# A change to a kernel

A Trainium2 kernel in Tile for eight cores. Each change is traced through the code before it is run; then its result is given, and at the end why.

## The inputs

From the reference program:

~~~python
kernel_name = 'mk_seq_postln_d2_jaxref_r8_a2d4ea'
~~~

The reference program's inputs, by name, type and shape, before any split over the cores:

~~~text
L0_attn_x: bfloat16 [8, 256, 256]
L0_attn_W_in: bfloat16 [1024, 256]
L0_attn_conv_w: bfloat16 [512, 1, 4]
L0_attn_conv_b: bfloat16 [512]
L0_attn_W_out: bfloat16 [256, 512]
L0_attn_W_mlp1: bfloat16 [1024, 256]
L0_attn_W_mlp2: bfloat16 [256, 1024]
L0_ffn_gate_w: bfloat16 [32, 256]
L0_ffn_Wg: bfloat16 [32, 256, 96]
L0_ffn_Wu: bfloat16 [32, 256, 96]
L0_ffn_Wd: bfloat16 [32, 96, 256]
L0_ffn_cWg: bfloat16 [16, 256, 128]
L0_ffn_cWu: bfloat16 [16, 256, 128]
L0_ffn_cWd: bfloat16 [16, 128, 256]
L1_attn_Wq: bfloat16 [256, 2048]
L1_attn_bq: bfloat16 [2048]
L1_attn_Wk: bfloat16 [256, 512]
L1_attn_bk: bfloat16 [512]
L1_attn_Wv: bfloat16 [256, 512]
L1_attn_bv: bfloat16 [512]
L1_attn_Wo: bfloat16 [2048, 256]
L1_attn_bo: bfloat16 [256]
L1_ffn_gate_weight: bfloat16 [16, 256]
L1_ffn_gate_up_weights: bfloat16 [16, 352, 256]
L1_ffn_down_weights: bfloat16 [16, 256, 176]
L1_ffn_shared_gate_up: bfloat16 [704, 256]
L1_ffn_shared_down: bfloat16 [256, 352]
~~~

## The kernel

This version passes the check below. Parts that the changes do not touch are left out, as marked.

~~~python
import contextlib
import concourse.bass as bass
import concourse.tile as tile
from concourse import mybir
F32 = mybir.dt.float32
F16 = mybir.dt.float16
BF16 = mybir.dt.bfloat16
ACT = mybir.ActivationFunctionType
ALU = mybir.AluOpType
AX = mybir.AxisListType
ENG = mybir.EngineType
PSUM = bass.MemoryType.PSUM
CHIP = [list(range(8))]
HALF = (slice(0, 128), slice(128, 256))
# ... lines 15 to 26 left out
class _K:
    def __init__(self, tc, ins, outs):
        self.tc, self.nc, self.ins, self.outs = tc, tc.nc, ins, outs
    def run(self):
        tc = self.tc
        with contextlib.ExitStack() as st:
            self.const = st.enter_context(tc.tile_pool(name="const", bufs=1))
            self.wt = st.enter_context(tc.tile_pool(name="wt", bufs=1))
# ... lines 35 to 41 stand in the diff
            self.loads()
            self.stage_a()
# ... lines 44 to 51 stand in the diff
        nc, ins, const, wt, act = self.nc, self.ins, self.const, self.wt, self.act
        nc.scalar.preload_act_table(ACT.Silu)
        x2 = const.tile([128, 2, 256], BF16, name="x")
        nc.sync.dma_start(out=x2[:], in_=ins["L0_attn_x"][0].rearrange("(t p) d -> p t d", t=2))
        self.x = [x2[:, t, :] for t in range(2)]
        wa = wt.tile([128, 7168], BF16, tag="wa", name="wa")
        self.w_in = wa[:, 0:2048].rearrange("p (k e) -> p k e", k=2)
        self.w_out = wa[:, 2048:3072].rearrange("p (k e) -> p k e", k=4)
        self.w_m1 = wa[:, 3072:5120].rearrange("p (k e) -> p k e", k=2)
        self.w_m2 = wa[:, 5120:7168].rearrange("p (k e) -> p k e", k=8)
        for q in range(2):
            nc.sync.dma_start_transpose(out=self.w_in[:, :, q * 512:(q + 1) * 512],
                                        in_=ins["L0_attn_W_in"][q * 512:(q + 1) * 512, :])
        nc.sync.dma_start_transpose(out=self.w_out, in_=ins["L0_attn_W_out"][:, :])
        nc.sync.dma_start_transpose(out=self.w_m1, in_=ins["L0_attn_W_mlp1"][:, :])
        nc.sync.dma_start_transpose(out=self.w_m2, in_=ins["L0_attn_W_mlp2"][:, :])
        self.idh = const.tile([128, 128], F16, name="idh")
        self.idb = const.tile([128, 128], BF16, name="idb")
        self.id2 = const.tile([128, 2, 128], F16, name="id2")
        self.mhalf = const.tile([128, 2], F32, name="mhalf")
        rows = const.tile([32, 128], BF16, name="rows")
# ... lines 73 to 79 stand in the diff
        for t in (self.idb, self.idh):
            nc.vector.memset(t[:], 1.0)
            nc.gpsimd.affine_select(out=t[:], in_=t[:], pattern=[[-1, 128]], compare_op=ALU.is_equal,
                                    fill=0.0, base=0, channel_multiplier=1)
        for t in range(2):
            nc.gpsimd.tensor_copy(self.id2[:, t, :], self.idh[:])
        nc.scalar.dma_start(out=cw16[:], in_=ins["L0_attn_conv_w"].rearrange("(j p) o c -> p j (o c)", p=128))
        nc.gpsimd.dma_start(out=rows[0:4, :], in_=ins["L0_attn_conv_b"].rearrange("(j p) -> j p", p=128))
        stg = act.tile([128, 10240], BF16, tag="cwb", name="stg")
        rawB = stg[:, 0:1536].rearrange("p (a c) -> p a c", a=4)
        self.mineB = [act.tile([128, n, 4, 128], BF16, name=f"mineB{q}") for q, n in enumerate((1, 2, 2))]
        for gu, nw in enumerate(("L0_ffn_Wg", "L0_ffn_Wu")):
            for k in range(2):
                nc.sync.dma_start(out=rawB[:, gu * 2 + k, :].rearrange("p (e i) -> p e i", e=4),
                                  in_=ins[nw][:, k * 128:(k + 1) * 128, :].rearrange("e p i -> p e i"))
        for gu, ns in enumerate(("L0_ffn_cWg", "L0_ffn_cWu")):
            for c in range(2):
                nc.sync.dma_start(out=self.mineB[2][:, c, gu * 2:gu * 2 + 2, :],
                                  in_=ins[ns][c].rearrange("(k p) i -> p k i", k=2))
        self.rawB, self.small = rawB, (rows, cw16, g0, g1)
    def loads_d(self):
        nc, ins, wt, act = self.nc, self.ins, self.wt, self.act
# ... lines 102 to 104 left out
        for dst, src in ((self.rawD, ins["L1_ffn_gate_up_weights"].rearrange("e r h -> (e r) h")),
                         (self.rawS, ins["L1_ffn_shared_gate_up"])):
            nc.sync.dma_start(out=dst[:, 0:5, :], in_=src[0:640, :].rearrange("(c p) h -> p c h", p=128))
            nc.sync.dma_start(out=dst[0:64, 5, :], in_=src[640:704, :])
        dn = self.dn = raw[0:32, 3072:6272]
        dsrc = ins["L1_ffn_down_weights"].rearrange("e h i -> h e i")
# ... lines 111 to 113 left out
        nc.sync.dma_start(out=dn[:, 2816:3168], in_=ins["L1_ffn_shared_down"][:, :])
# ... lines 115 to 137 left out
        ps = bank()
# ... lines 139 to 142 left out
    def diags(self, js, eng):
# ... lines 144 to 146 left out
        for j in js:
            for c in range(4):
                dst, w = self.diag[j // 2][:, j % 2, c, :], self.conv_w[:, j, c:c + 1]
# ... lines 150 to 153 left out
    def smalls1(self):
        nc, const = self.nc, self.const
        rows, cw16, g0, g1 = self.small
        ps = self.ptr.tile([128, 1024], BF16, tag="trp", name="trp")
        nc.tensor.transpose(ps[:, 0:32], rows[:], self.idb[0:32, 0:32])
        self.vecs = const.tile([128, 32], F32, name="vecs")
        nc.vector.tensor_copy(self.vecs[:], ps[:, 0:32])
    def smalls2(self):
        nc, const, ins = self.nc, self.const, self.ins
        rows, cw16, g0, g1 = self.small
        self.gw0 = const.tile([128, 2, 32], BF16, name="gw0")
        self.gw1 = const.tile([128, 2, 16], BF16, name="gw1")
        ps = self.ptr.tile([128, 1024], BF16, tag="trp", name="trp")
# ... lines 167 to 171 left out
        self.qscale = float(1.0 / (128.0 ** 0.5))
        self.bqs = const.tile([128, 16], F32, name="bqs")
        nc.vector.tensor_scalar(self.bqs[:], self.vecs[:, 4:20], self.qscale, None, op0=ALU.mult)
    def gather_b(self):
        nc, wt = self.nc, self.wt
        def pack(n, q):
            return lambda: nc.gpsimd.tensor_copy(self.mineB[n][:, q - n], self.rawB[:, :, q * 128:(q + 1) * 128])
        self.Bt = [wt.tile([128, 8, n, 4, 128], BF16, tag=f"b{q}", name=f"B{q}") for q, n in enumerate((1, 2, 2))]
        self.send(self.Bt, self.mineB, ["p n a i -> p (n a i)"] * 3, ["p r n a i -> p r (n a i)"] * 3, ["R p f -> S p R f"] * 3,
                  [(pack(0, 0),), (pack(1, 1), pack(1, 2)), ()])
    def gather_d(self):
# ... lines 183 to 186 left out
        self.send([self.D, self.Dr, self.wdT], [self.mineD, self.mineDr, self.mineWd],
                  ["p e k g i -> p (e k g i)", "p k g e i -> p (k g) (e i)", "p j h -> p (j h)"],
                  ["p r e a i -> p r (e a i)", "p a r i -> p a r i", "p r f -> p r f"],
                  ["R p f -> S p R f", "R p a i -> S p a R i", "R p f -> S p R f"], [()] * 3)
    def send(self, dst, src, spat, dpat, pats, prep):
        with self.tc.collective(replica_groups=CHIP, shared_outs=[d[:] for d in dst], sems=len(dst)) as cc:
            incs = []
            for sem, d, s, sp, dp, p, pre in zip(cc.sems, dst, src, spat, dpat, pats, prep):
                for f in pre:
                    f()
                incs.append(cc.remote_dma_broadcast_einops(d[:].rearrange(dp), s[:].rearrange(sp), remote_sem=sem, repeat=p))
            for sem, inc, d in zip(cc.sems, incs, dst):
                cc.wait_inc(sem, inc, acquire=[d[:]])
    def loads_b2(self):
        nc, ins, wt = self.nc, self.ins, self.wt
# ... lines 202 to 205 left out
        nc.sync.dma_start(out=self.wd[:], in_=ins["L0_ffn_Wd"].rearrange("e i h -> (e i) h").rearrange("(j p) h -> p j h", p=128))
        nc.sync.dma_start(out=self.cwd[:], in_=ins["L0_ffn_cWd"].rearrange("e p h -> p e h"))
    def loads_c(self):
        nc, ins, wt = self.nc, self.ins, self.wt
        self.wk = wt.tile([128, 2, 512], BF16, name="wk")
        self.wv = wt.tile([128, 2, 512], BF16, name="wv")
        self.wq = wt.tile([128, 2, 2048], BF16, name="wq")
        self.wo = wt.tile([128, 16, 256], BF16, name="wo")
        nc.sync.dma_start(out=self.bv[:], in_=ins["L1_attn_bv"].rearrange("(o d) -> o d", o=1).to_broadcast([128, 512]))
        for w, nm in ((self.wk, "Wk"), (self.wv, "Wv"), (self.wq, "Wq")):
            nc.sync.dma_start(out=w[:], in_=ins["L1_attn_" + nm].rearrange("(p k) c -> p k c", k=2))
        nc.sync.dma_start(out=self.wo[:], in_=ins["L1_attn_Wo"].rearrange("(h p) c -> p h c", p=128))
    def trans(self, src16, dst, t, inter=False, eng=None):
        nc = self.nc
        ps = self.ptr.tile([128, 2, 128], F16, tag="trp", name="trh")
        for k in range(2):
            s = src16.rearrange("t (p k) -> t k p", k=2)[:, k, :] if inter else src16[:, k * 128:(k + 1) * 128]
            nc.tensor.transpose(ps[:, k, :], s, self.idh[:])
        if eng is nc.scalar:
# ... lines 225 to 241 stand in the diff
        v = tmp.tile([128, 1], F32, name="rs_v")
# ... lines 243 to 269 stand in the diff
        ss = tmp.tile([128, 2], F32, name="ss")
        sq0, sq1 = (tmp.tile([128, 256], F32, tag="x2", name="sq") for _ in range(2))
        nc.vector.scalar_tensor_tensor(sq0[:], self.x[0], 1.0, self.x[0], op0=ALU.mult, op1=ALU.mult, accum_out=ss[:, 0:1])
        nc.scalar.activation(sq1[:], self.x[1], ACT.Square, accum_out=ss[:, 1:2])
        rows, cw16, g0, g1 = self.small
        ins = self.ins
        self.conv_w = self.const.tile([128, 4, 4], F32, name="conv_w")
        nc.vector.tensor_copy(self.conv_w[:], cw16[:])
        nc.scalar.dma_start(out=rows[20:24, :], in_=ins["L1_attn_bk"].rearrange("(j p) -> j p", p=128))
        v = tmp.tile([128, 2], F32, name="rx_v")
        nc.vector.tensor_scalar(v[:], ss[:], 1e-24, 1.0 / 256, op0=ALU.max, op1=ALU.mult)
        rx = tmp.tile([128, 2], F32, name="rx")
        nc.gpsimd.tensor_tensor(rx[:], v[:], self.mhalf[:], op=ALU.pow)
        hi = [tmp.tile([128, 256], F16, name="h_hi") for t in range(2)]
        lo = [tmp.tile([128, 256], F16, name="h_lo") for t in range(2)]
        for t in range(2):
            nc.vector.tensor_scalar(hi[t][:], self.x[t], rx[:, t:t + 1], None, op0=ALU.mult)
        for t in range(2):
            nc.vector.scalar_tensor_tensor(lo[t][:], self.x[t], rx[:, t:t + 1], hi[t][:], op0=ALU.mult, op1=ALU.subtract)
        self.diags((1,), nc.gpsimd)
        self.diags((3,), nc.scalar)
        for t in range(2):
            self.trans(hi[t][:], hT[0], t, eng=nc.scalar)
        self.diags((2,), nc.vector)
        nc.scalar.dma_start(out=rows[4:20, :], in_=ins["L1_attn_bq"].rearrange("(j p) -> j p", p=128))
        for t in range(2):
            self.trans(lo[t][:], hT[1], t)
        self.diags((0,), nc.vector)
        def proj(dst, e0):
            for p in range(2):
                for k in range(2):
                    self.mm(dst, self.w_in[:, k, e0:e0 + 128], hT[p][:, k, :], p + k == 0, p + k == 2)
        xp = {}
        xh = self.wt.tile([128, 2, 4, 260], F16, tag="wq", name="xh")
        nc.gpsimd.memset(xh[:, :, :, 0:4], 0.0)
        def split(b):
            for j in (2 * b, 2 * b + 1):
                nc.scalar.copy(xh[:, 0, j, 4:260], xp[b][:, j % 2, :])
                nc.vector.tensor_tensor(xh[:, 1, j, 4:260], xp[b][:, j % 2, :], xh[:, 0, j, 4:260], op=ALU.subtract)
        def conv(b):
            cv = self.mm4("cv")
            for j in (2 * b, 2 * b + 1):
                n = 0
                for p in range(2):
                    for c in range(4):
                        self.mm(cv[:, j % 2, :], self.diag[j // 2][:, j % 2, c, :], xh[:, p, j, c + 1:c + 257], n == 0, n == 7)
                        n += 1
            return cv
        szx = self.wt.tile([128, 2, 4, 256], F32, tag="wo", name="szx")
        sz, sx = szx[:, 0], szx[:, 1]
        yf = [act.tile([128, 256], F32, tag=f"oT{j}", name=f"yf{j}") for j in range(4)]
        ys = [act.tile([128, 2, 256], F16, tag=f"oT{4 + j}", name=f"ys{j}") for j in range(4)]
        def gate(b, cv, z):
            js = slice(2 * b, 2 * b + 2)
            nc.scalar.activation(sz[:, js, :], z[:], ACT.Silu)
            for j in (2 * b, 2 * b + 1):
                nc.scalar.activation(sx[:, j, :], cv[:, j % 2, :], ACT.Silu, bias=self.vecs[:, j:j + 1])
            for j in (2 * b, 2 * b + 1):
                nc.vector.tensor_tensor(ys[j][:, 0, :], sx[:, j, :], sz[:, j, :], op=ALU.mult)
                nc.vector.tensor_tensor(yf[j][:], sx[:, j, :], sz[:, j, :], op=ALU.mult)
                nc.vector.tensor_tensor(ys[j][:, 1, :], yf[j][:], ys[j][:, 0, :], op=ALU.subtract)
        for b in (1, 0):
            xp[b] = self.mm4("xp")
# ... lines 333 to 336 left out
        za = self.mm4("za")
        for q in range(2):
            proj(za[:, q, :], 512 + (2 + q) * 128)
        split(0)
        cva = conv(1)
        zb = self.mm4("zb")
        for q in range(2):
            proj(zb[:, q, :], 512 + q * 128)
        cvb = conv(0)
        gate(1, cva, za)
# ... lines 347 to 353 stand in the diff
        po = [self.pacc.tile([128, 256], F32, tag="acc_ps", name="po") for _ in range(2)]
        n = 0
        for j in (2, 3, 0, 1):
            for y in range(2):
                for t in range(2):
                    self.mm(po[t][:], ys[j][:, y, HALF[t]], self.w_out[:, j, :], n == 0, n == 7)
                n += 1
        x1 = [act.tile([128, 256], F32, tag=f"xB{t}", name=f"x1_{t}") for t in range(2)]
        xx1 = [act.tile([128, 256], F32, tag=f"V{t}", name=f"xx1_{t}") for t in range(2)]
        h2 = [tmp.tile([128, 256], F16, tag="h_hi", name="h2") for t in range(2)]
        for t in range(2):
            nc.vector.tensor_tensor(h2[t][:], po[t][:], self.x[t], op=ALU.add)
        for t in range(2):
            self.trans(h2[t][:], h2T, t, eng=(nc.vector, nc.scalar)[t])
        for t in range(2):
            nc.vector.tensor_tensor(x1[t][:], po[t][:], self.x[t], op=ALU.add)
        ss2 = tmp.tile([128, 2], F32, name="ss2")
        for t in range(2):
            nc.gpsimd.tensor_tensor(xx1[t][:], x1[t][:], self.x[t], op=ALU.add)
            sq = tmp.tile([128, 256], F32, tag="x2", name="sq")
            nc.scalar.activation(sq[:], x1[t][:], ACT.Square, accum_out=ss2[:, t:t + 1])
# ... lines 375 to 381 stand in the diff
                        self.mm(ps[:, q, :], self.w_m1[:, k, e0:e0 + 128], h2T[:, k, HALF[t]], k == 0, k == 1)
                if b:
                    nc.scalar.activation(rl[t][:, 4 * b:4 * b + 4, :], ps[:], ACT.Relu)
                else:
                    nc.vector.tensor_scalar(rl[t][:, 0:4, :], ps[:], 0.0, None, op0=ALU.max)
        v2 = tmp.tile([128, 2], F32, name="rx_v")
        nc.vector.tensor_scalar(v2[:], ss2[:], 1e-24, 1.0 / 256, op0=ALU.max, op1=ALU.mult)
# ... lines 389 to 406 stand in the diff
            n = 0
            for src in srcs:
                for k in range(2):
                    self.mm(lg[:, t, 0:E], src[:, k, HALF[t]], gw[:, k, :], n == 0, n == 2 * len(srcs) - 1)
                    n += 1
        return lg
    def route_1(self, lg, E):
        nc, tmp = self.nc, self.tmp
        m8 = tmp.tile([128, 2, 8], F32, name="m8")
        nb = tmp.tile([128, 2], F32, name="nb")
        for t in range(2):
            nc.vector.max(m8[:, t, :], lg[:, t, 0:E])
        nc.vector.tensor_scalar(nb[:], m8[:, :, 0], -0.5, None, op0=ALU.mult)
        th = tmp.tile([128, 2, E], F32, name="th")
# ... lines 421 to 431 stand in the diff
        if renorm:
            nc.vector.scalar_tensor_tensor(ex[:], th[:], 1.0, den[:], op0=ALU.add, op1=ALU.mult)
        for t in range(2):
            if not renorm:
                nc.vector.scalar_tensor_tensor(ex[:, t], th[:, t], 1.0, den[:, t], op0=ALU.add, op1=ALU.mult, accum_out=sm[:, t:t + 1])
            nc.vector.scalar_tensor_tensor(mk[:, t], lg[:, t, 0:E], m8[:, t, 3:4], ex[:, t], op0=ALU.is_ge, op1=ALU.mult,
                                           **(dict(accum_out=sm[:, t:t + 1]) if renorm else {}))
        rs = tmp.tile([128, 2], F32, name="rsum")
        nc.vector.reciprocal(rs[:], sm[:])
        return mk, rs
    def route_t(self, cwh, n, dst):
        nc = self.nc
        ps = self.ptr.tile([48, 256], F16, tag="trp", name="cwp")
        for t in range(2):
            nc.tensor.transpose(ps[0:n, HALF[t]], cwh[:, t, 0:n], self.idh[:])
        nc.vector.tensor_copy(dst, ps[0:n, :])
    def gu_alloc(self, jj):
        g, u = self.mm4("g"), self.mm4("u")
        return g, u
    def gu_mm(self, jj, w, gu, col, xT, ts):
        for i, dst in enumerate(gu):
            for q in range(w):
                for k in range(2):
                    self.mm(dst[:, q, ts], col(jj * 2 + q, i, k), xT[:, k, ts], k == 0, k == 1)
    def gu_act(self, jj, w, gu, name):
        nc = self.nc
        sg = self.tmp.tile([128, 2, 256], F16, tag="PT", name="sg", bufs=3)
        nc.scalar.activation(sg[:, 0:w], gu[0][:, 0:w], ACT.Silu)
        at = self.act.tile([128, 2, 256], F16, tag=f"a{jj}", name=f"{name}{jj}")
        nc.vector.tensor_tensor(at[:, 0:w], sg[:, 0:w], gu[1][:, 0:w], op=ALU.mult)
        return at
    def ffn(self, ntile, ncw, col, xT, name, route, cwb_of, first_mult, per):
        nc = self.nc
        npair = (ntile + 1) // 2
        a, done = [], 0
        ncp = (ncw + 1) // 2
        def mult(upto):
            nonlocal done
# ... lines 470 to 476 stand in the diff
        for t in range(2):
            self.gu_mm(0, 2, g0, col, xT, HALF[t])
            self.gu_mm(1, 2, g1, col, xT, HALF[t])
        for jj in range(npair):
            w = min(2, ntile - 2 * jj)
            if jj < 2:
                gu = (g0, g1)[jj]
            else:
                gu = self.gu_alloc(jj)
                self.gu_mm(jj, w, gu, col, xT, full)
            a.append(self.gu_act(jj, w, gu, name))
            if jj in route:
                route[jj]()
            if jj >= first_mult:
# ... lines 491 to 511 stand in the diff
            nc.vector.tensor_tensor(sp[:], pair[:, :, :, 0], pair[:, :, :, 1], op=ALU.add)
            for t in range(2):
                nc.vector.tensor_scalar(cwh[:, t, 0:32], mk[:, t], rs[:, t:t + 1], None, op0=ALU.mult)
                nc.vector.tensor_scalar(cwh[:, t, 32:48].rearrange("p (c r) -> p r c", c=2), sp[:, t].rearrange("p (r c) -> p r c", c=2),
                                        rs[:, t:t + 1], 0.05, op0=ALU.mult, op1=ALU.mult)
            S["cwh"] = cwh
        def r2():
            cwT = act.tile([48, 256], F16, name="cwT")
            self.route_t(S["cwh"], 48, cwT[:])
            cwd_ = self.dram.tile([48, 256], F16, name="cwdram")
            nc.sync.dma_start(out=cwd_[:], in_=cwT[:])
            cwb = act.tile([128, 40, 256], F16, tag="cwb", name="cwb")
            big = cwd_[0:32].rearrange("(m f) t -> f m t", f=4)
            dst = cwb[:, 0:24, :].rearrange("p (r m) t -> p r m t", r=3)
            for r, p0, p1, f in ((0, 0, 96, 0), (0, 96, 128, 1), (1, 0, 64, 1), (1, 64, 128, 2), (2, 0, 32, 2), (2, 32, 128, 3)):
                nc.sync.dma_start(out=dst[p0:p1, r], in_=big[f:f + 1].to_broadcast([p1 - p0, 8, 256]))
            nc.sync.dma_start(out=cwb[:, 24:40, :], in_=cwd_[32:48].rearrange("(o c) t -> o c t", o=1).to_broadcast([128, 16, 256]))
            S["cwb"] = cwb
            self.loads_c()
            self.loads_d()
        def col(j, gu, k):
            if j < 8:
# ... lines 534 to 579 stand in the diff
            self.mm(self.qps[p][:, q, ts], self.wq[:, k, h * 128:(h + 1) * 128], self.xBT[:, k, ts], k == 0, k == 1)
    def stage_c(self):
# ... lines 582 to 616 stand in the diff
            nc.vector.tensor_reduce(nm[:], Ss[h][:], axis=AX.X, op=ALU.max, negate=True)
            Ps[h] = tmp.tile([128, 2, 256], F16, name="P", bufs=5)
            sms[h] = tmp.tile([128, 2], F32, name="psm", bufs=5)
            for t in range(2):
                nc.scalar.activation(Ps[h][:, t, :], Ss[h][:, t, :], ACT.Exp, bias=nm[:, t:t + 1], accum_out=sms[h][:, t:t + 1])
        def st_R(h):
            rs = tmp.tile([128, 2], F32, name="prs", bufs=4)
            nc.vector.reciprocal(rs[:], sms[h][:])
            dg[h] = tmp.tile([128, 2, 128], F16, name="dg", bufs=4)
            nc.gpsimd.tensor_tensor(dg[h][:], self.id2[:], rs[:].rearrange("p (t o) -> p t o", o=1).to_broadcast([128, 2, 128]), op=ALU.mult)
        def st_T(h):
            pT = self.ptr.tile([128, 2, 256], F32, tag="trp", name="pTp")
            for t in range(2):
                for kt in range(2):
                    self.mm(pT[:, kt, HALF[t]], Ps[h][:, t, HALF[kt]], dg[h][:, t, :], True, True)
            PTs[h] = tmp.tile([128, 2, 256], F16, name="PT", bufs=3)
# ... lines 633 to 635 left out
                nc.vector.tensor_copy(PTs[h][:], pT[:])
        def st_V(h):
            kv = h // 4
            if h % 2 == 0:
                pos[h // 2] = self.pacc.tile([128, 2, 256], F32, tag="acc_ps", name="po")
            for kt in range(2):
                self.mm(pos[h // 2][:, h % 2, :], V[kt][:, kv * 128:(kv + 1) * 128], PTs[h][:, kt, :], kt == 0, kt == 1)
            if h % 2:
# ... lines 644 to 697 stand in the diff
        def r0():
# ... lines 699 to 705 stand in the diff
                                        rs[:, t:t + 1], None, op0=ALU.mult)
            S["cwh"] = cwh
        def r2():
            cwT = act.tile([16, 256], F16, name="cwT1")
            self.route_t(S["cwh"], 16, cwT[:])
            cwx = self.dram.tile([16, 256], F16, name="cwx")
            nc.sync.dma_start(out=cwx[:], in_=cwT[:])
            cwb = act.tile([128, 40, 256], F16, tag="cwb", name="cwb1")
            for e in range(2):
                nc.sync.dma_start(out=cwb[:, e * 8:e * 8 + 8, :],
                                  in_=cwx[e * 8:e * 8 + 8].rearrange("(o e) t -> o e t", o=1).to_broadcast([128, 8, 256]))
            rem = cwb[:, 16:22, :].rearrange("p (d m) t -> p m d t", d=2)
            src = cwx[:].rearrange("(e d r) t -> e r d t", e=2, d=2)
            n = 0
            for m in range(3):
                for e in range(8):
                    lo, hi = max(e * 48 - m * 128, 0), min(e * 48 + 48 - m * 128, 128)
                    if lo < hi:
                        n += 1
                        (nc.sync if n % 2 else nc.gpsimd).dma_start(out=rem[lo:hi, m], in_=src[e % 2, e // 2:e // 2 + 1].to_broadcast([hi - lo, 2, 256]))
            S["cwb"] = cwb
        def col(j, gu, k):
            if j < 16:
                return self.D[:, j % 8, j // 8, k * 2 + gu, :]
            if j < 22:
                return self.Dr[:, k * 2 + gu].rearrange("p r i -> p (r i)")[:, (j - 16) * 128:(j - 15) * 128]
            return self.shT[gu][:, k, (j - 22) * 128:(j - 21) * 128]
# ... lines 733 to 753 stand in the diff
~~~

## The check

Each version is built for the chip and then run in the instruction-level simulator with its race detector on. The run must end, and the outputs must be finite and agree with the reference within bounds. A version can fail by a data race, a semaphore race, a deadlock, NaN or inf, wrong values, a read of memory that it has not written, or a refusal by the build. The simulator fills memory that was never written with NaN and refuses most reads of bytes that still belong to an earlier tile. Tile gives a tile its slot at its first write; tiles of one tag take their slots in the order in which the code first writes them, while other ready work may be reordered; a deadlock over slots is found when the kernel is built.

## Change 1, to the kernel above

~~~diff
--- before.py
+++ after.py
@@ -35,7 +35,8 @@
             self.act = st.enter_context(tc.tile_pool(name="act", bufs=1))
             self.tmp = st.enter_context(tc.tile_pool(name="tmp", bufs=2))
             self.dram = st.enter_context(tc.tile_pool(name="dram", bufs=1, space=bass.MemoryType.DRAM))
-            self.pmm = st.enter_context(tc.tile_pool(name="pmm", bufs=4, space=PSUM))
+            self.pmm = st.enter_context(tc.tile_pool(name="pmm", bufs=1, space=PSUM))
+            self.nmm = 0
             self.pacc = st.enter_context(tc.tile_pool(name="pacc", bufs=2, space=PSUM))
             self.ptr = st.enter_context(tc.tile_pool(name="ptr", bufs=2, space=PSUM))
             st.enter_context(tc.manual_schedule(engines={ENG.PE, ENG.Activation, ENG.DVE, ENG.Pool, ENG.SP}))
@@ -44,8 +45,11 @@
             self.stage_b()
             self.stage_c()
             self.stage_d()
-    def mm4(self, name="mm"):
-        return self.pmm.tile([128, 2, 256], F32, tag="mm", name=name)
+    def mm4(self, name="mm", tag=None, shape=(128, 2, 256)):
+        if tag is None:
+            tag = "mx" if self.nmm % 4 == 3 else "mm"
+            self.nmm += 1
+        return self.pmm.tile(list(shape), F32, tag=tag, bufs=3 if tag == "mm" else 1, name=name)
     def mm(self, out, lhsT, rhs, start, stop):
         self.nc.tensor.matmul(out, lhsT, rhs, start=start, stop=stop)
     def loads(self):
@@ -73,7 +77,9 @@
         cw16 = const.tile([128, 4, 4], BF16, name="cw16")
         g0 = const.tile([32, 256], BF16, name="g0")
         g1 = const.tile([16, 256], BF16, name="g1")
-        self.bo = const.tile([128, 256], BF16, name="bo")
+        self.bo = const.tile([1, 256], BF16, name="bo")
+        self.ones = const.tile([1, 128], BF16, name="ones")
+        nc.vector.memset(self.ones[:], 1.0)
         self.bv = const.tile([128, 512], BF16, name="bv")
         nc.vector.memset(rows[:], 0.0)
         nc.vector.memset(self.mhalf[:], -0.5)
@@ -225,17 +231,11 @@
             nc.scalar.copy(dst[:, :, HALF[t]], ps[:])
         else:
             nc.vector.tensor_copy(dst[:, :, HALF[t]], ps[:])
-    def norm_add(self, ps, resid, scale=None):
-        nc, tmp = self.nc, self.tmp
-        x2 = tmp.tile([128, 256], F32, name="x2")
-        if scale is None:
-            nc.vector.tensor_tensor(x2[:], ps, resid[:], op=ALU.add)
-        else:
-            nc.vector.scalar_tensor_tensor(x2[:], ps, scale, resid[:], op0=ALU.mult, op1=ALU.add)
-        st = tmp.tile([128, 6], F32, name="bnst")
-        nc.vector.bn_stats(st[:], x2[:])
-        return x2, st
-    def norm_rs(self, x2, st):
+    def norm_sum(self, src):
+        st = self.tmp.tile([128, 6], F32, name="bnst")
+        self.nc.vector.bn_stats(st[:], src)
+        return self.norm_rs(src, st)
+    def norm_rs(self, src, st):
         nc, tmp = self.nc, self.tmp
         mv = tmp.tile([128, 2], F32, name="bnmv")
         nc.vector.bn_aggr(mv[:], st[:])
@@ -243,27 +243,36 @@
         nc.vector.tensor_scalar(v[:], mv[:, 1:2], 1e-5, None, op0=ALU.add)
         r = tmp.tile([128, 1], F32, name="rs_r")
         nc.gpsimd.tensor_tensor(r[:], v[:], self.mhalf[:, 0:1], op=ALU.pow)
-        return x2, mv, r
-    def norm_sum(self, ps, resid, scale=None):
-        return self.norm_rs(*self.norm_add(ps, resid, scale))
-    def norm2(self, ps, resid, scale, dst):
-        hi = [self.tmp.tile([128, 256], F16, tag="h_lo", name="sp_hi") for t in range(2)]
-        s0 = self.norm_sum(ps[0], resid[0], scale[0])
-        a1 = self.norm_add(ps[1], resid[1], scale[1])
+        return src, mv, r
+    def norm_hi(self, s, out):
+        src, mv, r = s
+        self.nc.vector.tensor_scalar(out, src, mv[:, 0:1], r[:], op0=ALU.subtract, op1=ALU.mult)
+    def norm_lo(self, s, hi, lo):
+        nc = self.nc
+        src, mv, r = s
+        nmr = self.tmp.tile([128, 1], F32, name="nmr")
+        nc.vector.tensor_scalar(nmr[:], mv[:, 0:1], r[:], -1.0, op0=ALU.mult, op1=ALU.mult)
+        full = self.tmp.tile([128, 256], F32, tag="x2", name="full")
+        nc.scalar.activation(full[:], src, ACT.Identity, scale=r[:], bias=nmr[:])
+        nc.gpsimd.tensor_tensor(lo, full[:], hi, op=ALU.subtract)
+    def norm2(self, srcs, hi, dst, pre=None):
+        pre = pre or (lambda t: None)
+        pre(0)
+        s0 = self.norm_sum(srcs[0])
+        pre(1)
+        st = self.tmp.tile([128, 6], F32, name="bnst")
+        self.nc.vector.bn_stats(st[:], srcs[1])
         self.norm_hi(s0, hi[0][:])
-        s1 = self.norm_rs(*a1)
+        s1 = self.norm_rs(srcs[1], st)
         self.trans(hi[0][:], dst, 0)
         self.norm_hi(s1, hi[1][:])
         self.trans(hi[1][:], dst, 1)
-        return [s0, s1], hi
-    def norm_hi(self, s, out):
-        x2, mv, r = s
-        self.nc.vector.tensor_scalar(out, x2[:], mv[:, 0:1], r[:], op0=ALU.subtract, op1=ALU.mult)
-    def norm_full(self, s, out):
-        x2, mv, r = s
-        nmr = self.tmp.tile([128, 1], F32, name="nmr")
-        self.nc.vector.tensor_scalar(nmr[:], mv[:, 0:1], r[:], -1.0, op0=ALU.mult, op1=ALU.mult)
-        self.nc.scalar.activation(out, x2[:], ACT.Identity, scale=r[:], bias=nmr[:])
+        return [s0, s1]
+    def res(self, nm):
+        return [[self.act.tile([128, 256], F16, tag=f"r{nm}{p}{t}", name=f"r{nm}{p}{t}") for t in range(2)] for p in "hl"]
+    def add_res(self, ps, rs, t):
+        for i, p in enumerate(rs):
+            self.mm(ps, self.idh[:], p[t][:], i == 0, False)
     def stage_a(self):
         nc, act, tmp = self.nc, self.act, self.tmp
         hT = [act.tile([128, 2, 256], F16, tag=f"a{16 + i}", name=f"hT{i}") for i in range(2)]
@@ -347,7 +356,7 @@
         gate(0, cvb, zb)
         nc.gpsimd.dma_start(out=g0[:], in_=ins["L0_ffn_gate_w"][:, :])
         nc.gpsimd.dma_start(out=g1[:], in_=ins["L1_ffn_gate_weight"][:, :])
-        nc.gpsimd.dma_start(out=self.bo[:], in_=ins["L1_attn_bo"].rearrange("(o d) -> o d", o=1).to_broadcast([128, 256]))
+        nc.gpsimd.dma_start(out=self.bo[:], in_=ins["L1_attn_bo"].rearrange("(o d) -> o d", o=1))
         self.gather_b()
         self.loads_b2()
         h2T = act.tile([128, 2, 256], F16, tag="xBT", name="h2T")
@@ -375,7 +384,7 @@
         rl = [(act, self.wt)[t].tile([128, 8, 128], F16, tag=("kT", "wv")[t], name=f"rl{t}") for t in range(2)]
         for t in range(2):
             for b in range(2):
-                ps = self.pmm.tile([128, 4, 128], F32, tag="mm", name="m1")
+                ps = self.mm4("m1", shape=(128, 4, 128))
                 for q in range(4):
                     e0 = (b * 4 + q) * 128
                     for k in range(2):
@@ -389,18 +398,19 @@
         r2 = tmp.tile([128, 2], F32, name="rx")
         nc.gpsimd.tensor_tensor(r2[:], v2[:], self.mhalf[:], op=ALU.pow)
         self.smalls2()
-        self.xA = [act.tile([128, 256], F32, name=f"xA{t}") for t in range(2)]
         self.xAT, self.xATl = (act.tile([128, 2, 256], F16, name=n) for n in ("xAT", "xATl"))
         pm = []
         for t in range(2):
             pm.append(self.pacc.tile([128, 256], F32, tag="acc_ps", name="pm"))
             for j in range(8):
                 self.mm(pm[t][:], rl[t][:, j, :], self.w_m2[:, j, :], j == 0, j == 7)
-        S, hi = self.norm2([p[:] for p in pm], xx1, [r2[:, t:t + 1] for t in range(2)], self.xAT)
-        self.lo = [tmp.tile([128, 256], F16, name=f"sp_lo{t}") for t in range(2)]
-        for t in range(2):
-            self.norm_full(S[t], self.xA[t][:])
-            nc.gpsimd.tensor_tensor(self.lo[t][:], self.xA[t][:], hi[t][:], op=ALU.subtract)
+        x2 = [tmp.tile([128, 256], F32, name="x2") for t in range(2)]
+        def pre(t):
+            nc.vector.scalar_tensor_tensor(x2[t][:], pm[t][:], r2[:, t:t + 1], xx1[t][:], op0=ALU.mult, op1=ALU.add)
+        self.rA = self.res("a")
+        S = self.norm2([x[:] for x in x2], self.rA[0], self.xAT, pre)
+        for t in range(2):
+            self.norm_lo(S[t], self.rA[0][t][:], self.rA[1][t][:])
     def route_logits(self, srcs, gw, E):
         lg = self.ptr.tile([128, 2, 32], F32, tag="trp", name="lg")
         for t in range(2):
@@ -421,11 +431,14 @@
         for t in range(2):
             nc.scalar.activation(th[:, t, :], lg[:, t, 0:E], ACT.Tanh, bias=nb[:, t:t + 1], scale=0.5)
         return m8, th
-    def route_2(self, lg, m8, th, E, renorm):
+    def route_2(self, th, E):
         nc, tmp = self.nc, self.tmp
         den = tmp.tile([128, 2, E], F32, name="den")
         nc.vector.tensor_scalar(den[:], th[:], -1.0, 1.0, op0=ALU.mult, op1=ALU.add)
         nc.vector.reciprocal(den[:], den[:])
+        return den
+    def route_3(self, lg, m8, th, den, E, renorm):
+        nc, tmp = self.nc, self.tmp
         ex = tmp.tile([128, 2, E], F32, name="ex")
         mk = tmp.tile([128, 2, E], F32, name="mk")
         sm = tmp.tile([128, 2], F32, name="sm")
@@ -470,7 +483,8 @@
             cwb = cwb_of()
             while done < min(upto, ncp):
                 w = min(2, ncw - 2 * done)
-                nc.vector.tensor_tensor(a[done][:, 0:w], a[done][:, 0:w], cwb[:, done * 2:done * 2 + w, :], op=ALU.mult)
+                eng = nc.gpsimd if done % 3 == 2 else nc.vector
+                eng.tensor_tensor(a[done][:, 0:w], a[done][:, 0:w], cwb[:, done * 2:done * 2 + w, :], op=ALU.mult)
                 done += 1
         full = slice(0, 256)
         g0, g1 = self.gu_alloc(0), self.gu_alloc(1)
@@ -491,21 +505,26 @@
                 mult(min(jj + 1, done + per))
         mult(npair)
         return a
-    def down(self, ntile, a, wcol, t):
+    def down(self, ntile, a, wcol, t, rs):
         ps = self.pacc.tile([128, 256], F32, tag="acc_ps", name="dn")
+        self.add_res(ps[:], rs, t)
         for j in range(ntile):
-            self.mm(ps[:], a[j // 2][:, j % 2, HALF[t]], wcol(j), j == 0, j == ntile - 1)
+            self.mm(ps[:], a[j // 2][:, j % 2, HALF[t]], wcol(j), False, j == ntile - 1)
         return ps
     def stage_b(self):
         nc, act, tmp = self.nc, self.act, self.tmp
         S = {}
         def r0():
             for t in range(2):
-                self.trans(self.lo[t][:], self.xATl, t, eng=nc.scalar)
+                self.trans(self.rA[1][t][:], self.xATl, t, eng=nc.scalar)
             S["lg"] = self.route_logits((self.xAT, self.xATl), self.gw0, 32)
             S["m8"], S["th"] = self.route_1(S["lg"], 32)
         def r1():
-            mk, rs = self.route_2(S["lg"], S["m8"], S["th"], 32, True)
+            S["den"] = self.route_2(S["th"], 32)
+        def r1b():
+            S["mk"] = self.route_3(S["lg"], S["m8"], S["th"], S["den"], 32, True)
+        def r1c():
+            mk, rs = S["mk"]
             cwh = tmp.tile([128, 2, 48], F16, name="cwh")
             sp = tmp.tile([128, 2, 16], F32, name="spair")
             pair = mk[:].rearrange("p t (c two) -> p t c two", two=2)
@@ -534,46 +553,81 @@
                 return self.Bt[0][:, j, 0, gu * 2 + k, :]
             i = j // 8 - 1
             return self.Bt[1 + i // 2][:, j % 8, i % 2, gu * 2 + k, :]
-        a = self.ffn(40, 40, col, self.xAT, "aB", {1: r0, 2: r1, 4: r2}, lambda: S["cwb"], 11, 2)
+        a = self.ffn(40, 40, col, self.xAT, "aB", {1: r0, 2: r1, 3: r1b, 4: r1c, 6: r2}, lambda: S["cwb"], 11, 2)
         nc.scalar.preload_act_table(ACT.Exp)
         self.xBT = act.tile([128, 2, 256], F16, name="xBT")
         wcol = lambda j: self.wd[:, 3 * (j % 8) + j // 8, :] if j < 24 else self.cwd[:, 2 * (j % 8) + (j - 24) // 8, :]
         ps = [self.pacc.tile([128, 256], F32, tag="acc_ps", name="dn") for t in range(2)]
         def down(t, j0, j1):
+            if j0 == 0:
+                self.add_res(ps[t][:], self.rA, t)
             for j in range(j0, j1):
-                self.mm(ps[t][:], a[j // 2][:, j % 2, HALF[t]], wcol(j), j == 0, j == 39)
+                self.mm(ps[t][:], a[j // 2][:, j % 2, HALF[t]], wcol(j), False, j == 39)
         down(0, 0, 40)
-        s0 = self.norm_sum(ps[0][:], self.xA[0])
-        hi = [tmp.tile([128, 256], F16, tag="h_lo", name="sp_hi") for t in range(2)]
-        xb = [act.tile([128, 256], F32, name=f"xB{t}") for t in range(2)]
+        s0 = self.norm_sum(ps[0][:])
+        self.rB = self.res("b")
         prep = self.prep_d()
         for j in range(0, 25, 5):
             down(1, j, j + 5)
             next(prep)
-        self.norm_hi(s0, hi[0][:])
-        self.trans(hi[0][:], self.xBT, 0, inter=True)
-        self.norm_full(s0, xb[0][:])
-        down(1, 25, 40)
+        self.norm_hi(s0, self.rB[0][0][:])
+        self.trans(self.rB[0][0][:], self.xBT, 0, inter=True)
+        self.norm_lo(s0, self.rB[0][0][:], self.rB[1][0][:])
+        down(1, 25, 31)
         self.c_pre(0)
-        s1 = self.norm_sum(ps[1][:], self.xA[1])
-        self.norm_hi(s1, hi[1][:])
-        self.trans(hi[1][:], self.xBT, 1, inter=True)
-        self.norm_full(s1, xb[1][:])
-        self.xB = xb
+        down(1, 31, 40)
+        self.s1 = s1 = self.norm_sum(ps[1][:])
+        self.norm_hi(s1, self.rB[0][1][:])
+        self.trans(self.rB[0][1][:], self.xBT, 1, inter=True)
         self.gather_d()
-        for xb in self.xB:
-            nc.gpsimd.tensor_tensor(xb[:], xb[:], self.bo[:], op=ALU.add)
     def c_pre(self, t):
+        nc, act = self.nc, self.act
         if t == 0:
-            self.kps = [self.mm4("kps") for _ in range(2)]
-            self.qps = {p: self.mm4("qps") for p in range(2)}
-        xT = self.xBT
+            self.kps = [self.mm4("kps", "mm"), self.mm4("kps", "mx")]
+            self.qps = {p: self.mm4("qps", "mm") for p in range(2)}
+            self.kT = act.tile([128, 4, 256], F16, name="kT")
+            self.qT = {p: act.tile([128, 2, 256], F16, tag=f"a{p}", name=f"qT{p}") for p in range(2)}
+            self.V = []
+        xT, ts = self.xBT, HALF[t]
+        dve, scl = nc.vector, nc.scalar
+        for q in range(2):
+            self.q_mm(0, q, ts)
+        self.q_evac(0, ts, (scl, scl) if t == 0 else (dve, scl))
         for v in range(4):
             for k in range(2):
-                self.mm(self.kps[v // 2][:, v % 2, HALF[t]], self.wk[:, k, v * 128:(v + 1) * 128], xT[:, k, HALF[t]], k == 0, k == 1)
-        for p in range(2):
-            for q in range(2):
-                self.q_mm(p, q, HALF[t])
+                self.mm(self.kps[v // 2][:, v % 2, ts], self.wk[:, k, v * 128:(v + 1) * 128], xT[:, k, ts], k == 0, k == 1)
+            if t == 0:
+                self.k_evac(v, ts, scl)
+        if t:
+            self.k_evac(0, ts, dve)
+            self.k_evac(1, ts, scl)
+        for q in range(2):
+            self.q_mm(1, q, ts)
+        if t == 0:
+            self.q_evac(1, ts, (scl, scl))
+            self.v_proj(0)
+    def q_evac(self, p, ts, engs):
+        nc = self.nc
+        for q in range(2):
+            h = 2 * p + q
+            if engs[q] is nc.scalar:
+                nc.scalar.activation(self.qT[p][:, q, ts], self.qps[p][:, q, ts], ACT.Identity, bias=self.bqs[:, h:h + 1], scale=self.qscale)
+            else:
+                nc.vector.tensor_scalar(self.qT[p][:, q, ts], self.qps[p][:, q, ts], self.qscale, self.bqs[:, h:h + 1], op0=ALU.mult, op1=ALU.add)
+    def k_evac(self, v, ts, eng):
+        nc = self.nc
+        dst, src, b = self.kT[:, v, ts], self.kps[v // 2][:, v % 2, ts], self.vecs[:, 20 + v:21 + v]
+        if eng is nc.scalar:
+            nc.scalar.activation(dst, src, ACT.Identity, bias=b)
+        else:
+            nc.vector.tensor_scalar(dst, src, b, None, op0=ALU.add)
+    def v_proj(self, t):
+        ps = self.pacc.tile([128, 512], F32, tag="acc_ps", name="mmv")
+        for k in range(2):
+            self.mm(ps[:], self.xBT[:, k, HALF[t]], self.wv[:, k, :], k == 0, k == 1)
+        vt = self.act.tile([128, 512], F16, name=f"V{t}")
+        self.nc.vector.tensor_tensor(vt[:], ps[:], self.bv[:], op=ALU.add)
+        self.V.append(vt)
     def q_mm(self, p, q, ts):
         h = 2 * p + q
         for k in range(2):
@@ -582,35 +636,11 @@
         nc, act, tmp = self.nc, self.act, self.tmp
         xT = self.xBT
         self.c_pre(1)
-        kT = act.tile([128, 4, 256], F16, name="kT")
-        qT = {}
-        def q_evac(p, both_act=False):
-            qT[p] = act.tile([128, 2, 256], F16, tag=f"a{p}", name=f"qT{p}")
-            for q in range(2):
-                h = 2 * p + q
-                if q or both_act:
-                    nc.scalar.activation(qT[p][:, q, :], self.qps[p][:, q, :], ACT.Identity, bias=self.bqs[:, h:h + 1], scale=self.qscale)
-                else:
-                    nc.vector.tensor_scalar(qT[p][:, q, :], self.qps[p][:, q, :], self.qscale, self.bqs[:, h:h + 1], op0=ALU.mult, op1=ALU.add)
-        def k_evac(v, eng):
-            if eng is nc.scalar:
-                nc.scalar.activation(kT[:, v, :], self.kps[v // 2][:, v % 2, :], ACT.Identity, bias=self.vecs[:, 20 + v:21 + v])
-            else:
-                nc.vector.tensor_scalar(kT[:, v, :], self.kps[v // 2][:, v % 2, :], self.vecs[:, 20 + v:21 + v], None, op0=ALU.add)
-        k_evac(0, nc.vector)
-        q_evac(0)
-        k_evac(1, nc.scalar)
-        V = []
-        def v_proj(t):
-            ps = self.pacc.tile([128, 512], F32, tag="acc_ps", name="mmv")
-            for k in range(2):
-                self.mm(ps[:], xT[:, k, HALF[t]], self.wv[:, k, :], k == 0, k == 1)
-            vt = act.tile([128, 512], F16, name=f"V{t}")
-            nc.vector.tensor_tensor(vt[:], ps[:], self.bv[:], op=ALU.add)
-            V.append(vt)
+        kT, qT, V = self.kT, self.qT, self.V
+        full = slice(0, 256)
         Ss, Ps, sms, dg, PTs, oT, pos = {}, {}, {}, {}, {}, [], {}
         def st_S(h):
-            Ss[h] = self.mm4("S")
+            Ss[h] = self.mm4("S", "mm")
             for t in range(2):
                 self.mm(Ss[h][:, t, :], qT[h // 2][:, h % 2, HALF[t]], kT[:, h // 4, :], True, True)
             nm = tmp.tile([128, 2], F32, name="nm", bufs=4)
@@ -644,54 +674,58 @@
                 o = act.tile([128, 2, 256], F16, tag=f"oT{h // 2}", name=f"oT{h // 2}")
                 nc.scalar.copy(o[:], pos[h // 2][:])
                 oT.append(o)
-        wo_ps = []
-        def st_W(t, h0, h1):
-            for h in range(h0, h1):
-                self.mm(wo_ps[t][:, 0, :], oT[h // 2][:, h % 2, HALF[t]], self.wo[:, h, :], h == 0, h == 15)
-        LT, LV = 3, 4
+        self.rC = self.res("c")
+        wo = []
+        def st_W(p, ts=(0, 1)):
+            if not wo:
+                wo.append(self.mm4("wo_ps", "mx"))
+                for t in range(2):
+                    self.add_res(wo[0][:, t, :], self.rB, t)
+                    self.mm(wo[0][:, t, :], self.ones[:], self.bo[:], False, False)
+            for t in ts:
+                for h in (2 * p, 2 * p + 1):
+                    self.mm(wo[0][:, t, :], oT[p][:, h % 2, HALF[t]], self.wo[:, h, :], False, h == 15)
+        LT, LV, LW = 3, 4, 6
         for i in range(16):
             st_S(i)
             if i == 0:
-                k_evac(2, nc.scalar)
-                k_evac(3, nc.vector)
-                v_proj(0)
-            if i == 1:
-                q_evac(1)
-                v_proj(1)
+                self.q_evac(1, HALF[1], (nc.vector, nc.scalar))
+                self.v_proj(1)
+                self.k_evac(2, HALF[1], nc.scalar)
+                self.k_evac(3, HALF[1], nc.scalar)
+            if i == 2:
+                self.norm_lo(self.s1, self.rB[0][1][:], self.rB[1][1][:])
             if i % 2 == 0 and 2 <= i // 2 + 2 <= 7:
                 p = i // 2 + 2
-                self.qps[p] = self.mm4("qps")
+                qT[p] = act.tile([128, 2, 256], F16, tag=f"a{p}", name=f"qT{p}")
+                self.qps[p] = self.mm4("qps", "mm")
                 for q in range(2):
-                    self.q_mm(p, q, slice(0, 256))
-                q_evac(p)
+                    self.q_mm(p, q, full)
+                self.q_evac(p, full, (nc.vector, nc.scalar))
             if i >= 1:
                 st_R(i - 1)
             if i >= LT:
                 st_T(i - LT)
             if i >= LV:
                 st_V(i - LV)
+            if i >= LW + 1 and (i - LW) % 2:
+                st_W((i - LW) // 2)
         st_R(15)
-        wo_ps = [self.mm4("wo_ps") for _ in range(2)]
         nc.scalar.preload_act_table(ACT.Silu)
         st_T(13)
-        st_W(0, 0, 10)
         st_V(12)
         st_T(14)
-        st_W(1, 0, 10)
         st_V(13)
+        st_W(5)
         st_T(15)
-        st_W(0, 10, 12)
-        st_W(1, 10, 12)
         st_V(14)
         st_V(15)
-        st_W(0, 12, 16)
-        self.xC, self.xCT = [], act.tile([128, 2, 256], F16, tag="mineB0", name="xCT")
-        st_W(1, 12, 16)
-        N, hi = self.norm2([p[:, 0, :] for p in wo_ps], self.xB, [None, None], self.xCT)
-        for t in range(2):
-            xc = act.tile([128, 256], F32, tag=f"mineB{t + 1}", name=f"xC{t}")
-            self.norm_full(N[t], xc[:])
-            self.xC.append(xc)
+        st_W(6)
+        self.xCT = act.tile([128, 2, 256], F16, tag="mineB0", name="xCT")
+        st_W(7)
+        N = self.norm2([wo[0][:, t, :] for t in range(2)], self.rC[0], self.xCT)
+        for t in range(2):
+            self.norm_lo(N[t], self.rC[0][t][:], self.rC[1][t][:])
     def stage_d(self):
         nc, act, tmp = self.nc, self.act, self.tmp
         S = {}
@@ -699,7 +733,10 @@
             S["lg"] = self.route_logits((self.xCT,), self.gw1, 16)
             S["m8"], S["th"] = self.route_1(S["lg"], 16)
         def r1():
-            mk, rs = self.route_2(S["lg"], S["m8"], S["th"], 16, False)
+            S["den"] = self.route_2(S["th"], 16)
+            S["mk"] = self.route_3(S["lg"], S["m8"], S["th"], S["den"], 16, False)
+        def r1b():
+            mk, rs = S["mk"]
             cwh = tmp.tile([128, 2, 48], F16, name="cwh")
             for t in range(2):
                 nc.vector.tensor_scalar(cwh[:, t, 0:16].rearrange("p (e r) -> p r e", e=2), mk[:, t].rearrange("p (r e) -> p r e", e=2),
@@ -733,21 +770,23 @@
         def wcol(j):
             i = 2 * (j % 8) + j // 8 if j < 16 else j
             return self.wdT[:, :, i * 32:(i + 1) * 32]
-        a = self.ffn(25, 22, col, self.xCT, "aD", {0: r0, 1: r1, 3: r2}, lambda: S["cwb"], 9, 2)
+        a = self.ffn(25, 22, col, self.xCT, "aD", {0: r0, 1: r1, 2: r1b, 3: r2}, lambda: S["cwb"], 9, 2)
         fin = [act.tile([128, 256], BF16, tag=f"a{18 + t}", name=f"fin{t}") for t in range(2)]
         both = self.wt.tile([128, 2, 8, 256], BF16, tag="wa", name="every")
         every = [both[:, t] for t in range(2)]
         out = self.outs[0].rearrange("r (t p) d -> t p r d", p=128)
-        with self.tc.collective(replica_groups=CHIP, shared_outs=[both[:]], sems=2) as cc:
-            ps = [self.down(25, a, wcol, t) for t in range(2)]
+        pieces = ((0, 0, 128), (1, 0, 64), (1, 64, 128))
+        with self.tc.collective(replica_groups=CHIP, shared_outs=[both[:]], sems=3) as cc:
+            ps = [self.down(25, a, wcol, t, self.rC) for t in range(2)]
             incs = []
-            for t in range(2):
-                s = self.norm_sum(ps[t][:], self.xC[t])
-                self.norm_hi(s, fin[t][:])
-                incs.append(cc.remote_dma_broadcast_einops(every[t], fin[t][:], remote_sem=cc.sems[t], repeat="R p f -> S p R f"))
-            for t in range(2):
-                cc.wait_inc(cc.sems[t], incs[t], acquire=[every[t]])
-            for t in range(2):
-                nc.sync.dma_start(out=out[t], in_=every[t])
+            for i, (t, p0, p1) in enumerate(pieces):
+                if p0 == 0:
+                    s = self.norm_sum(ps[t][:])
+                    self.norm_hi(s, fin[t][:])
+                incs.append(cc.remote_dma_broadcast_einops(every[t][p0:p1], fin[t][p0:p1, :], remote_sem=cc.sems[i], repeat="R p f -> S p R f"))
+            for i, (t, p0, p1) in enumerate(pieces):
+                cc.wait_inc(cc.sems[i], incs[i], acquire=[every[t][p0:p1]])
+            for t, p0, p1 in pieces:
+                nc.sync.dma_start(out=out[t, p0:p1], in_=every[t][p0:p1])
 def kernel(tc: tile.TileContext, ins: dict, outs: list) -> None:
     _K(tc, ins, outs).run()
~~~

### Trace

1. Hunks in order.
- Pools: `pmm` goes to `bufs=1`, with a counter `nmm`.
- `mm4`: tag "mm" has 3 banks and "mx" has 1; every fourth untagged call takes "mx".
- `bo` becomes [1,256]; new `ones` [1,128].
- `norm_add`, `norm_full` and the old `norm2` go. `norm_sum`, `norm_rs`, `norm_hi`, `norm_lo`, a new `norm2`, `res` and `add_res` come. `norm_lo` has a scratch `full` with tag "x2" in `tmp`.
- Stage A: `bo` load; `m1` through `mm4`; the tail makes two `x2` tiles, `rA`, `norm2(..., pre)` and `norm_lo`.
- Routing is split into `route_2` and `route_3`; `mult` sends every third product to gpsimd.
- `down` starts from the residual through `add_res`.
- Stage B: the last norm reads PSUM; `c_pre` evacuates q and k and projects V.
- Stage C: one bank `wo` in "mx" for both halves; `norm_lo(self.s1)` at i == 2.
- Stage D: routing steps; three broadcast pieces with three semaphores.

2. Do the PSUM banks fit? "mm" 3, "mx" 1, `pacc` 2, `ptr` 2 make 8, and each [128,2,256] F32 tile is 2048 bytes per partition, one bank. The eight banks that the Trainium skill's PSUM page gives are filled exactly.

3. Does the "mm"/"mx" rotation block? Stage A calls `mm4` for xp, xp, za, cv, zb, cv and four m1, ten calls. Calls 0 to 2 are xp[1], xp[0], za in "mm"; call 3 (cva) is "mx"; calls 4 and 5 (zb, cvb) reuse the xp banks, whose readers (`split`) stand before them in the text. Call 7 (an m1) is "mx", after cva is read in `gate(1, cva, za)`. The order holds.

4. `ones` and `bo`: `nc.vector.memset(self.ones[:], 1.0)` stands in `loads`, and `bo` is loaded in stage A by gpsimd DMA before stage C reads it. Both matmul operands are BF16 on one partition. Written before read.

5. `norm_lo` operands: the activation reads `src` (SBUF or PSUM) and writes `full` in SBUF; `nc.gpsimd.tensor_tensor(lo, full[:], hi, ...)` touches SBUF only. So gpsimd never meets PSUM.

6. Slots of tag "x2" in `tmp`, which has `bufs=2`. The stage A tail is `x2 = [tmp.tile([128, 256], F32, name="x2") for t in range(2)]`, without a tag. Which tag does it get? Lists such as `[act.tile([128, 256], F32, name=f"xB{t}") ...]` with two live tiles in the one-slot `act` pool, and `x1` borrowing `tag=f"xB{t}"`, show that the name is the default tag. So these two tiles have tag "x2", shared with `sq` and with `full`.

7. Run by hand. The two `sq` tiles of the ss2 loop are written and done with; x2[0] and x2[1] then take both slots, at `pre(0)` and `pre(1)`. `norm2` returns `[s0, s1]` with `src` = x2[0][:] and x2[1][:]. Then `norm_lo(S[0], ...)` runs: `full = self.tmp.tile([128, 256], F32, tag="x2", name="full")`, first written by `nc.scalar.activation(full[:], src, ACT.Identity, ...)`.
That instruction needs a slot of "x2". Can x2[0]'s be free? Its last reader is this very activation (`src` = x2[0]), so its release comes only after it. Can x2[1]'s? It is read by `norm_lo(S[1], ...)`, the next call, whose activation follows on the same in-order ScalarE list. Neither slot can be released before the instruction that asks for one. It waits on itself: a deadlock over slots, found at build. The old code wrote its result to `self.xA[t]` in `act`, so it asked for no third slot.

8. Do the other `norm_lo` calls have this? In stages B and C `src` is PSUM, so `full` takes a slot freed by an earlier tile. Only the stage A tail is affected.

9. Stage B/C order of `pacc`: ps[0] is last read by `norm_lo(s0)` before `c_pre(0)` makes `mmv`, so V0's bank comes free. ps[1] is held until i == 2; `v_proj(1)` at i == 0 takes the bank of V0, and `st_V` starts at i = 4. No cycle. `qT[0]` and `qT[1]` take tags a0 and a1, whose aB readers (`down(1, 0, 5)`) are already past.

10. "mm" in stage C: qps[0], kps[0], qps[1] fill three. S(0) takes the bank of qps[0], evacuated in `c_pre(1)`; qps[2] needs another, and kps[0] was evacuated by `k_evac(0)` and `k_evac(1)`. At i = 2, S(2) and qps[3] find banks of tiles already read. Middle trips alternate alike.

11. The `wo` bank: in `st_W`, for t = 0 `add_res` starts with `i == 0`, adds lo and then bias with start False. For t = 1 `add_res` starts again in the same bank and the same quadrants. The Trainium skill's PSUM page says that such a start clears the written bits of the whole 2 KiB bank, not only of the columns written. The next matmul into `wo[0][:, 0, :]` has start False and finds its bits clear, so it overwrites: residual and bias of half 0 are lost. This is a second fault, of wrong values, but met only at run time.

12. `down` in stages B and D uses one tile per t, so no group of another half clears its bits. The final pieces (0,0,128), (1,0,64), (1,64,128) each have their semaphore and wait, and the out DMA covers the same rows.

13. Weighing: step 7 is certain on every schedule and comes when the kernel is built, before step 11's lost residual can be computed. The forecast is a slot deadlock on tag "x2" at the end of stage A; were that absent, the values would be wrong.

Verdict before the run: it deadlocks (chance of passing: 3 in 100).

### Result

The version deadlocked.

~~~text
concourse.bass_interp.DeadlockException: Deadlock detected!
Tile full_511 (needed by I-512, InstActivation from kernel.py::256) is waiting for a slot of tag 'x2' of pool 'tmp' (bufs=2); all of that tag's slots are held by x2_475, x2_476.
If the tiles on a line above must be live at the same time, raise bufs= for their tag or give some of them another tag.
Core 0, ins I-513, InstTensorTensor from kernel.py::257 deadlocked waiting for instruction I-512, InstActivation from kernel.py::256 to complete in instruction I-513
Core 0, ins I-517, InstActivation from kernel.py::256 deadlocked waiting for instruction I-512, InstActivation from kernel.py::256 to start in instruction I-517
Core 0, ins I-518, InstTensorTensor from kernel.py::257 deadlocked waiting for instruction I-517, InstActivation from kernel.py::256 to complete in instruction I-518
Core 0, ins I-518, InstTensorTensor from kernel.py::257 deadlocked waiting for instruction I-513, InstTensorTensor from kernel.py::257 to start in instruction I-518
Core 0, ins I-556, InstActivation from kernel.py::472 deadlocked waiting for instruction I-517, InstActivation from kernel.py::256 to start in instruction I-556
Core 0, ins I-558, InstTensorTensor from kernel.py::474 deadlocked waiting for instruction I-556, InstActivation from kernel.py::472 to complete in instruction I-558
Core 0, ins I-560, InstActivation from kernel.py::472 deadlocked waiting for instruction I-556, InstActivation from kernel.py::472 to start in instruction I-560
Core 0, ins I-562, InstTensorTensor from kernel.py::474 deadlocked waiting for instruction I-560, InstActivation from kernel.py::472 to complete in instruction I-562
Core 0, ins I-562, InstTensorTensor from kernel.py::474 deadlocked waiting for instruction I-558, InstTensorTensor from kernel.py::474 to start in instruction I-562
Core 0, ins I-564, InstMatmult from kernel.py::229 deadlocked waiting for
~~~

## Trying a fix

Step 7: I-512 needs a slot of 'x2' for full_511 while x2_475 and x2_476 hold both, so the stage A pair must leave that tag; act's xB0 and xB1 are idle after x1. Step 11's second start in wo's bank also needs removing.

~~~diff
--- before.py
+++ after.py
@@ -271,7 +271,7 @@
     def res(self, nm):
         return [[self.act.tile([128, 256], F16, tag=f"r{nm}{p}{t}", name=f"r{nm}{p}{t}") for t in range(2)] for p in "hl"]
-    def add_res(self, ps, rs, t):
+    def add_res(self, ps, rs, t, start=True):
         for i, p in enumerate(rs):
-            self.mm(ps, self.idh[:], p[t][:], i == 0, False)
+            self.mm(ps, self.idh[:], p[t][:], start and i == 0, False)
     def stage_a(self):
         nc, act, tmp = self.nc, self.act, self.tmp
@@ -405,5 +405,5 @@
             for j in range(8):
                 self.mm(pm[t][:], rl[t][:, j, :], self.w_m2[:, j, :], j == 0, j == 7)
-        x2 = [tmp.tile([128, 256], F32, name="x2") for t in range(2)]
+        x2 = [act.tile([128, 256], F32, tag=f"xB{t}", name=f"x2_{t}") for t in range(2)]
         def pre(t):
             nc.vector.scalar_tensor_tensor(x2[t][:], pm[t][:], r2[:, t:t + 1], xx1[t][:], op0=ALU.mult, op1=ALU.add)
@@ -681,5 +681,5 @@
                 wo.append(self.mm4("wo_ps", "mx"))
                 for t in range(2):
-                    self.add_res(wo[0][:, t, :], self.rB, t)
+                    self.add_res(wo[0][:, t, :], self.rB, t, t == 0)
                     self.mm(wo[0][:, t, :], self.ones[:], self.bo[:], False, False)
             for t in ts:
~~~

x1's readers feed ss2 and xx1, which x2 needs anyway, so reusing xB0 and xB1 adds no space and no cycle; full then follows finished sq tiles. In wo the one start clears the bank, half 1's first matmul overwrites its clear columns, and half 0 keeps its sum. The remaining risks are a check that dislikes a group without its own start, and the partial-partition broadcasts in stage D, which the deadlock kept from running. Chance of passing: 84 in 100.

The patched version stopped with an error in the simulator.

~~~text
concourse.bass_interp.WorkerFailure: Worker process crashed during simulation: 1 (exit code 1), 2 (exit code 1), 3 (exit code 1), 4 (exit code 1), 5 (exit code 1), 6 (exit code 1), 7 (exit code 1), 8 (exit code 1)
Worker 1 raised RuntimeError: I-1648: start=False matmul into wo_ps_1366 outside an open accumulation group in that PSUM bank (none started, already stopped, or the data belongs to another group): missing start=True?
(The other workers' errors are in this exception's `raised`, and on stderr.)
~~~

### A second try, on top of the first

The run shows that the slot fault is gone and that the wo part of the first patch fell short: it left one start for the bank but two stops. The message names I-1648, a start=False matmul into wo_ps_1366. The number 1648 lies far after 1366, so the refused matmul is most likely not half 1's first one, which stands just after the tile is made. In st_W(7), t=0 runs h=14 and h=15, and the latter has stop from `h == 15`. Then t=1 runs h=14 with start False, when the bank's only group is already stopped, the message's second alternative. Since both halves now share one group, the repair has to stop it once, at its last matmul, t=1 and h=15. The reads in norm2 stand after that matmul.

~~~diff
--- before.py
+++ after.py
@@ -685,5 +685,5 @@
             for t in ts:
                 for h in (2 * p, 2 * p + 1):
-                    self.mm(wo[0][:, t, :], oT[p][:, h % 2, HALF[t]], self.wo[:, h, :], False, h == 15)
+                    self.mm(wo[0][:, t, :], oT[p][:, h % 2, HALF[t]], self.wo[:, h, :], False, t == 1 and h == 15)
         LT, LV, LW = 3, 4, 6
         for i in range(16):
~~~

All matmuls into wo now fall between its one start and its one stop, so none meets a closed group, and the sums are unchanged. Half 0 is read only after the matmuls of both halves in program order. The risks are that the simulator wants a stop on half 0's own columns before it is read, and faults in stage D's partial broadcasts, which no run has reached. Chance of passing: 83 in 100.

The patched version passed the check.

The pass confirms that the slot cycle is gone and that one start and one stop for wo's bank satisfy the check; the patched version was not run on a chip. The patch cures the fault and gives up no part of the change. The `t == 0` argument was not tested alone; the last two runs differ only in the stop. A separate tag for `full` in `norm_lo` is another place to mend the deadlock.

## Why change 1 failed

The check states one half of the deciding rule, that a slot is given at first write; the message shows the other, that a tile keeps its slot while a reader of it is still to come. Before the change `norm_full` wrote its result to `self.xA[t]` in `act`, so the two sources in 'x2' met no third request while they were still to be read.

The second fault has two rules. By the Trainium skill's PSUM page, a start clears the written bits of the whole bank in the quadrants written, so interleaved halves that share a bank share one start. The first try's run shows the other: the simulator refuses a start=False matmul once the bank's group has been stopped, so the halves share one stop as well. The same page says that the stop flag has no observable effect on hardware, so the early stop is a fault for the check alone. Before the change each half had its own `wo_ps` tile, with its own start and stop.

On a chip. The build stops while the instructions are being ordered, so no program exists and nothing reaches a chip.

The trace in hindsight. Steps 6 and 7 decided it: two live x2 tiles, and a scratch of the same tag written by their own reader. The count in step 2, eight banks, and the ten calls of step 3 recount correctly.

The result settles that the two untagged x2 tiles carry tag 'x2', which step 6 inferred from the code. Step 11 saw the two starts in one bank but not the two stops; the first try's run failed on the early one, half 0's. The lost residual itself was never run, because the patched version starts the bank once and half 1 then overwrites where bits are clear. Steps 11 and 13 name wrong values as the outcome of the check, which is too sure: the simulator checks the accumulation groups, as the first try's run shows, so it may have stopped with an error and given no values.

To carry over. When a helper's scratch tile takes the tag of tiles that its caller passes in as sources, count the live tiles against `bufs`: if every holder is still to be read by the scratch's first write or by an instruction that must come after it, no slot can come free. Give two interleaved sums a PSUM bank each, or, as the patched version does, put them in disjoint columns of one bank with one start at the first matmul and one stop at the last.
